# Output stage rebuilt on 64×64 PE tiles, Newton chain on per-image 32×32 tiles, and stores moved from the ACT queue to the SP queue

A Trainium2 kernel in raw Bass, reviewed for correctness before it was run.

## The reference

~~~python
import numpy as np
import jax
import jax.numpy as jnp
def _softmax(x, axis=-1):
    return jax.nn.softmax(x, axis=axis)
def _gelu(x):
    return jax.nn.gelu(x, approximate=True)
def _silu(x):
    return jax.nn.silu(x)
def _sigmoid(x):
    return jax.nn.sigmoid(x)
def _layernorm(x, axis=-1, eps=1e-05):
    m = jnp.mean(x, axis=axis, keepdims=True)
    v = jnp.var(x, axis=axis, keepdims=True)
    return (x - m) / jnp.sqrt(v + eps)
def _scatter_add(tgt, idx, src, axis=0):
    return tgt.at[idx].add(src)
def _segment_sum(src, seg, n):
    return jax.ops.segment_sum(src, seg, n)
kernel_name = 'mk_conv_seq_d1_conv_nchw512_r2_243efe'
def setup_inputs(seed: int=0):
    np.random.seed(seed)
    _w = jnp.asarray
    def _rec_inputs():
        import jax
        import jax.numpy as jnp
        _gk = jax.random.key(seed)
        x = -9.26e-05 + 0.9999 * jax.random.normal(jax.random.fold_in(_gk, 1), (32, 256, 48, 48), jnp.float32)
        return x
    x = _rec_inputs()
    def _L0_conv_setup():
        import jax, jax.numpy as jnp
        import numpy as np
        G = 32
        EPS = 1e-05
        N_ITER = 10
        def isqrt_newton_schulz(A, num_iters):
            B, dim, _ = A.shape
            normA = jnp.linalg.norm(A.reshape(B, -1), axis=1)[:, None, None]
            Y = A / normA
            I = jnp.eye(dim, dtype=A.dtype)[None]
            Z = jnp.broadcast_to(I, A.shape)
            for _ in range(num_iters):
                T = 0.5 * (3.0 * I - Z @ Y)
                Y = Y @ T
                Z = T @ Z
            return Z / jnp.sqrt(normA)
        key = jax.random.key(seed)
        kx, kw, kb = jax.random.split(key, 3)
        x = jax.random.normal(kx, (32, 256, 48, 48), dtype=jnp.float32)
        weight1 = jnp.eye(G, dtype=jnp.float32)[None] + 0.01 * jax.random.normal(kw, (1, G, G), dtype=jnp.float32)
        bias1 = 0.01 * jax.random.normal(kb, (1, G, 1), dtype=jnp.float32)
        return {'x': x, 'weight1': weight1, 'bias1': bias1}
    _L0_conv_all = _L0_conv_setup()
    _L0_conv_in = {k: v for k, v in _L0_conv_all.items() if k in ('weight1', 'bias1')}
    del _L0_conv_all
    return {'x': x, 'L0_conv_weight1': _L0_conv_in['weight1'], 'L0_conv_bias1': _L0_conv_in['bias1']}
def reference(x, L0_conv_weight1, L0_conv_bias1):
    import jax
    import jax.numpy as jnp
    def _L0_conv_ref(x, weight1, bias1):
        import jax, jax.numpy as jnp
        import numpy as np
        G = 32
        EPS = 1e-05
        N_ITER = 10
        def isqrt_newton_schulz(A, num_iters):
            B, dim, _ = A.shape
            normA = jnp.linalg.norm(A.reshape(B, -1), axis=1)[:, None, None]
            Y = A / normA
            I = jnp.eye(dim, dtype=A.dtype)[None]
            Z = jnp.broadcast_to(I, A.shape)
            for _ in range(num_iters):
                T = 0.5 * (3.0 * I - Z @ Y)
                Y = Y @ T
                Z = T @ Z
            return Z / jnp.sqrt(normA)
        N, C, H, W = x.shape
        x1 = x.reshape(N, C // G, G, H, W).transpose(0, 2, 1, 3, 4).reshape(N, G, -1)
        mean = x1.mean(-1, keepdims=True)
        xc = x1 - mean
        M = xc.shape[2]
        cov = xc @ xc.transpose(0, 2, 1) / M + EPS * jnp.eye(G, dtype=x.dtype)
        decorr = isqrt_newton_schulz(cov, N_ITER)
        y = weight1 @ decorr @ xc + bias1
        return y.reshape(N, G, C // G, H, W).transpose(0, 2, 1, 3, 4).reshape(N, C, H, W)
    def _gn(v, G=32, eps=1e-05):
        B_, C_, H_, W_ = v.shape
        g = v.reshape(B_, G, C_ // G, H_, W_)
        m = jnp.mean(g, axis=(2, 3, 4), keepdims=True)
        s = jnp.var(g, axis=(2, 3, 4), keepdims=True)
        return ((g - m) / jnp.sqrt(s + eps)).reshape(v.shape)
    def _ln_c(v, eps=1e-06):
        m = jnp.mean(v, axis=1, keepdims=True)
        s = jnp.var(v, axis=1, keepdims=True)
        return (v - m) / jnp.sqrt(s + eps)
    def _ln_t(v, eps=1e-05):
        m = jnp.mean(v, axis=-1, keepdims=True)
        s = jnp.var(v, axis=-1, keepdims=True)
        return (v - m) / jnp.sqrt(s + eps)
    def _to_tokens(v):
        B_, C_, H_, W_ = v.shape
        return v.reshape(B_, C_, H_ * W_).transpose(0, 2, 1)
    def _from_tokens(t, like):
        B_, C_, H_, W_ = like.shape
        return t.transpose(0, 2, 1).reshape(B_, C_, H_, W_)
    x = _L0_conv_ref(x, L0_conv_weight1, L0_conv_bias1)
    return x
_drawn_inputs = setup_inputs
def setup_inputs(seed=0):
    import zlib
    import numpy as np
    out = dict(_drawn_inputs(seed))
    spreads = {}
    factors = {'L0_conv_bias1': 5.583}
    for name, (base, spread) in spreads.items():
        noise = np.random.default_rng([zlib.crc32(name.encode()), seed]).standard_normal(out[name].shape)
        drawn = base * np.exp(spread * noise) if base else spread * noise
        out[name] = jnp.asarray(drawn.astype(out[name].dtype))
    for name, factor in factors.items():
        out[name] = (out[name] * factor).astype(out[name].dtype)
    return out
~~~

## The kernel before

This version passed the check below.

~~~python
from contextlib import ExitStack
import concourse.bass as bass
from concourse import mybir
FP32 = mybir.dt.float32
FP32R = mybir.dt.float32r
ALU = mybir.AluOpType
ACT = mybir.ActivationFunctionType
AX = mybir.AxisListType
IMAGES, CHANNELS, PIXELS = 32, 256, 48 * 48
G = 32
P = 128
BLOCKS = P // G
HALVES = CHANNELS // P
SAMPLES = CHANNELS // G * PIXELS
EPS = 1e-5
NEWTON = 10
PAIR = 2
PAIRS = IMAGES // PAIR
SLOTS = 8
PERIOD = SLOTS // PAIR
Q = PAIR * G
SHIFT_PIXELS = PIXELS // 2
PIECES = 3
PIECE = PIXELS // PIECES
IMAGE_PIECES = HALVES * PIECES
TILES = PIECE // G
TILE = G + 4
SHIFT_AT = 1
CENTRE_PARTS = 2
CENTRES = HALVES * CENTRE_PARTS
FILL = 2
BANK = 512
GATHER, NORM, NEXT_0 = 0, 1, 2
FOLD = NEXT_0 + 1 + 2 * (NEWTON - 1)
SPREAD = FOLD + 1
STEPS = SPREAD + 1
ASIDE = NEXT_0 + 8
EXTRA = [int(ASIDE <= t < ASIDE + 4) for t in range(STEPS)]
DVE_OPS = [m + e for m, e in zip([4, 5] + [1] * (STEPS - 3) + [2], EXTRA)]
DVE_TOTAL = sum(DVE_OPS)
PLACES = [1, 2] + list(range(4, STEPS + 2))
FLAT = PAIR * IMAGE_PIECES
STEP_AT = {place: t for t, place in enumerate(PLACES)}
assert PLACES[-1] == 2 * FLAT
def works(*places):
    return [[(w[0], *map(int, w[1:].split("."))) for w in place.split()] for place in places]
BULK = works("", "T1.0", "T1.1", "", "T1.2", "T1.3 T1.4",
             "T1.5", "T1.6", "T1.7", "T1.8", "T1.9 E0", "T1.10",
             "T1.11 T2.0", "T2.1", "T2.2", "T2.3", "T2.4", "T2.5",
             "T2.6", "T2.7", "T2.8", "T2.9", "E1", "T2.10 T2.11")
CENTRE_AT = (1, 2, 3, 4)
FILL_SCALAR = {(0, 0): [(2, "sum")], (0, 1): [(2, (0, 1))], (0, 2): [(2, (2, 3))], (0, 3): [(3, "sum")],
               (1, 0): [(3, (0,))], (1, 1): [(3, (1,))], (1, 2): [(3, (2,))], (1, 3): [(3, (3,))],
               (1, 4): [(4, "sum")], (1, 5): [(4, (0, 1))], (1, 6): [(4, (2,))], (1, 7): [(4, (3,)), (5, "sum")],
               (1, 10): [(5, (0, 1))], (1, 11): [(5, (2, 3))]}
FILL_SHIFT = {(0, 2): 1, (0, 7): 2, (1, 0): 3, (1, 5): 4, (1, 10): 5}
C_COV, C_REST, C_OUTER, C_NORM = 0, G, G + 4, 2 * G + 4
C_PRODUCT, C_NEXT, C_SPREAD, C_OFFSET = 0, 2 * Q, 2 * Q, 0
def dve_after(step):
    return sum(DVE_OPS[:step + 1])
def dve_needed(step):
    return dve_after(step - 1) - EXTRA[step - 1]
def whiten(nc, x, weight, bias, out):
    x_v = x.rearrange("n (h p) a b -> n p h (a b)", h=HALVES)
    out_v = out.rearrange("n (h p) a b -> n p h (a b)", h=HALVES)
    ctx = ExitStack()
    with ctx:
        def sb(name, shape, dt=FP32):
            return ctx.enter_context(nc.sbuf_tensor(name, shape, dt))
        def pb(name, shape):
            return ctx.enter_context(nc.psum_tensor(name, shape, FP32))
        def sem(name):
            return ctx.enter_context(nc.semaphore(name))
        xs = [sb(f"image{i}", [P, HALVES, PIXELS]) for i in range(SLOTS)]
        xt = [sb(f"transposed{i}", [P, TILES, TILE]) for i in range(IMAGE_PIECES)]
        junk = sb("junk", [P, SHIFT_PIXELS], mybir.dt.bfloat16)
        eye = sb("eye", [P, P])
        eye_col = sb("eye_col", [P, G])
        mean_col = sb("mean_col", [P, G])
        shift_mat = sb("shift_mat", [P, P])
        blocks = sb("blocks", [P, BLOCKS, G])
        pick = sb("pick", [Q, PAIR, BLOCKS, G])
        eps_eye = sb("eps_eye", [Q, G])
        blocks2 = sb("blocks2", [Q, PAIR, G])
        eye15 = sb("eye15", [Q, 2, Q])
        w_nat = sb("w_nat", [P, G])
        w_t = sb("w_t", [P, G])
        b_col = sb("b_col", [P, 1])
        shift_sum = sb("shift_sum", [P, 2])
        shift = sb("shift", [P, 2])
        stats = sb("stats", [P, 2, PAIR, G + 1])
        d_col = sb("d_col", [Q, 1])
        d_mask = sb("d_mask", [Q, PAIR])
        outer = sb("outer", [Q, G])
        cov = sb("cov", [Q, G])
        cov_sq = sb("cov_sq", [Q, G])
        col_all = sb("col", [P, 11])
        yz_all = sb("yz", [P, 2, Q])
        tu_all = sb("tu", [P, 2, Q])
        col, yz, tu = col_all[0:Q, :], yz_all[0:Q], tu_all[0:Q]
        folded = sb("folded", [Q, BLOCKS, G])
        apply_w = sb("apply_w", [P, 2, PAIR, BLOCKS, G])
        y_bias = sb("y_bias", [P, 2, PAIR])
        credits = sb("credits", [P, 24])
        ROW, ROOT, RECIP, TWICE, HALF_RN, HALF_ROOT, RECIP2, QUOTIENT, RSQ = (col[:, i:i + 1] for i in range(9))
        cov_ps = pb("cov_ps", [P, 2, BANK])
        y_ps = pb("y_ps", [P, 2, 2, BANK])
        chain_ps = pb("chain_ps", [P, BANK])
        shift_ps = pb("shift_ps", [P, BANK])
        consts_in = sem("consts_in")
        first_in = sem("first_in")
        loaded = [[sem(f"loaded{i}_{h}") for h in range(HALVES)] for i in range(SLOTS)]
        stored = [[sem(f"stored{i}_{h}") for h in range(HALVES)] for i in range(SLOTS)]
        eye_ready = sem("eye_ready")
        setup_pool = sem("setup_pool")
        setup_dve = sem("setup_dve")
        shift_mat_ready = sem("shift_mat_ready")
        consts_ready = sem("consts_ready")
        summed = sem("summed")
        shift_ready = sem("shift_ready")
        shift_copied = sem("shift_copied")
        centred = sem("centred")
        transposed = sem("transposed")
        cov_done = sem("cov_done")
        cov_read = sem("cov_read")
        chain_pe = sem("chain_pe")
        chain_dve = sem("chain_dve")
        chain_act = sem("chain_act")
        y_done = sem("y_done")
        y_read = sem("y_read")
        block = ctx.enter_context(nc.Block())
        def exists(r, c):
            return not isinstance(r, int) or 0 <= c < PAIRS
        def image(r, c, i):
            return PAIR * PERIOD * r + PAIR * c + i
        def slot_of(c, i):
            return PAIR * (c % PERIOD) + i
        def later(c, i, d):
            return c + (i + d) // PAIR, (i + d) % PAIR
        def filling(r, c):
            return isinstance(r, int) and c < FILL
        def places(r, c):
            for f in range(FLAT):
                for m in range(2):
                    if f == 0 and m == 0:
                        t, pair = STEP_AT[2 * FLAT], c - 2
                    else:
                        t, pair = STEP_AT.get(2 * f + m), c - 1
                    yield f, m, t if exists(r, pair) else None, pair
        def output_at(c, f):
            pair, flat = (c - 2, f - 1) if f else (c - 3, FLAT - 1)
            return pair, flat // IMAGE_PIECES, flat % IMAGE_PIECES
        def phases(eng, phase):
            for c in range(PAIRS + 3):
                phase(0, c)
        def evenly(r, c):
            return isinstance(r, int) and c >= PAIRS
        def by_piece(r, c, i):
            return isinstance(r, int) and (c, i) == (PAIRS - 1, PAIR - 1)
        @block.sync
        def _(sp):
            for n in range(SLOTS):
                for h in range(HALVES):
                    a = 0
                    if n == h == 0:
                        a = SHIFT_PIXELS
                        sp.dma_start(xs[n][:, h, 0:a], x_v[n, :, h, 0:a]).then_inc(first_in, 16)
                    sp.dma_start(xs[n][:, h, a:], x_v[n, :, h, a:]).then_inc(loaded[n][h], 16)
                if n == PAIR - 1:
                    for b in range(BLOCKS):
                        sp.dma_start(w_nat[G * b:G * (b + 1), :], weight[0]).then_inc(consts_in, 16)
                        sp.dma_start(b_col[G * b:G * (b + 1), :], bias[0]).then_inc(consts_in, 16)
            for r in range(IMAGES // SLOTS - 1):
                for n in range(SLOTS):
                    for h in range(HALVES):
                        sp.wait_ge(stored[n][h], 16 * r + 16)
                        src = x_v[SLOTS * r + SLOTS + n, :, h, :]
                        sp.dma_start(xs[n][:, h, :], src).then_inc(loaded[n][h], 16)
        @block.gpsimd
        def _(pool):
            nc.gpsimd.memset(eye[:], 0.0).then_inc(setup_pool, 1)
            pool.wait_ge(setup_pool, 1)
            nc.gpsimd.affine_select(out=eye[:], in_=eye[:], compare_op=ALU.not_equal, fill=1.0, base=0,
                                    pattern=[[-1, P]], channel_multiplier=1).then_inc(eye_ready, 1)
        @block.scalar
        def _(act):
            def sum_shift(r, c, i):
                n = image(r, c, i)
                if isinstance(n, int) and n == 0:
                    act.wait_ge(first_in, 16)
                else:
                    act.wait_ge(loaded[slot_of(c, i)][0], 16 * (r + c // PERIOD) + 16)
                nc.scalar.activation(junk[:], xs[slot_of(c, i)][:, 0, 0:SHIFT_PIXELS], ACT.Identity,
                                     accum_out=shift_sum[:, i:i + 1]).then_inc(summed, 1)
            def centre(r, c, i, k):
                n = image(r, c, i)
                h, o = k // CENTRE_PARTS, k % CENTRE_PARTS * (PIXELS // CENTRE_PARTS)
                if k == 0:
                    act.wait_ge(shift_ready, n + 1)
                    nc.scalar.copy(shift[:, i:i + 1], shift_ps[:, 0:1]).then_inc(shift_copied, 1)
                    act.wait_ge(shift_copied, n + 1 + 1)
                part = xs[slot_of(c, i)][:, h, o:o + PIXELS // CENTRE_PARTS]
                if not (isinstance(n, int) and n == k == 0):
                    act.wait_ge(loaded[slot_of(c, i)][h], 16 * (r + c // PERIOD) + 16)
                nc.scalar.activation(part, part, ACT.Identity, bias=shift[:, i:i + 1]).then_inc(centred, 1)
            def output(r, c, i, q, even):
                m = IMAGE_PIECES * image(r, c, i) + q
                h, o = q // PIECES, q % PIECES * PIECE
                if i == 0 and q == 0:
                    act.wait_ge(chain_dve, DVE_TOTAL * (PERIOD * r + c) + DVE_TOTAL)
                act.wait_ge(y_done, m + 1)
                slot = xs[slot_of(c, i)]
                if even:
                    src = y_ps[:, q % 2, :, 0:PIECE // 2]
                    dst = slot[:, h, o:o + PIECE].rearrange("p (t s) -> p t s", t=2)
                else:
                    src = y_ps[:, q % 2].rearrange("p t s -> p (t s)")[:, 0:PIECE]
                    dst = slot[:, h, o:o + PIECE]
                nc.scalar.activation(dst, src, ACT.Identity,
                                     bias=y_bias[:, c % 2, i:i + 1]).then_inc(y_read, 1)
                if by_piece(r, c, i):
                    act.wait_ge(y_read, m + 1 + 2)
                    act.dma_start(out_v[image(r, c, i), :, h, o:o + PIECE], slot[:, h, o:o + PIECE]).then_inc(
                        stored[slot_of(c, i)][h], 16)
                elif q % PIECES == PIECES - 1:
                    act.wait_ge(y_read, m + 1 + 2)
                    n = image(r, c, i)
                    dst = out_v[n, :, h, :] if isinstance(n, int) else out_v[bass.ds(n, 1), :, h, :].rearrange("o p s -> p (o s)")
                    act.dma_start(dst, slot[:, h, :]).then_inc(stored[slot_of(c, i)][h], 16)
            def root(r, c, half):
                s = PERIOD * r + c
                if half:
                    act.wait_ge(chain_dve, DVE_TOTAL * s + dve_after(NORM))
                    nc.scalar.activation(HALF_ROOT, HALF_RN, ACT.Sqrt, scale=0.5).then_inc(chain_act, 1)
                else:
                    act.wait_ge(chain_pe, STEPS * s + NORM + 1)
                    nc.scalar.activation(ROOT, chain_ps[0:Q, C_NORM:C_NORM + 1], ACT.Sqrt).then_inc(chain_act, 1)
            def phase(r, c):
                for f in range(FLAT):
                    i, q = f // IMAGE_PIECES, f % IMAGE_PIECES
                    if f in (1, 2) and exists(r, c - 1):
                        root(r, c - 1, f == 2)
                    done = output_at(c, f)
                    if exists(r, done[0]):
                        output(r, *done, evenly(r, c))
                    ahead = later(c, i, 2)
                    if filling(r, c):
                        for n, what in FILL_SCALAR.get((c, f), []):
                            if what == "sum":
                                sum_shift(0, n // PAIR, n % PAIR)
                            else:
                                for k in what:
                                    centre(0, n // PAIR, n % PAIR, k)
                    elif exists(r, ahead[0]):
                        if q == 0:
                            sum_shift(r, *ahead)
                        for k, at in enumerate(CENTRE_AT):
                            if q == at:
                                centre(r, *ahead, k)
            for i in range(PAIR):
                sum_shift(0, 0, i)
                for k in range(CENTRES):
                    centre(0, 0, i, k)
            phases(act, phase)
            for n in range(SLOTS):
                for h in range(HALVES):
                    stores = IMAGES // SLOTS + (PIECES - 1 if n == SLOTS - 1 else 0)
                    act.wait_ge(stored[n][h], 16 * stores)
        @block.vector
        def _(dve):
            done = [0]
            def then(ins):
                done[0] += 1
                ins.then_inc(setup_dve, 1)
                dve.wait_ge(setup_dve, done[0])
            dve.wait_ge(eye_ready, 1)
            for b in range(BLOCKS):
                rows = slice(G * b, G * (b + 1))
                then(nc.vector.tensor_copy(eye_col[rows, :], eye[rows, rows]))
            for b in range(BLOCKS):
                then(nc.vector.tensor_scalar(shift_mat[:, G * b:G * (b + 1)], eye_col[:],
                                             -1.0 / (BLOCKS * SHIFT_PIXELS), None, ALU.mult))
            ahead = [shift_copied, shift_mat_ready] + [cov_read, y_read] * 2 + [cov_done] * IMAGE_PIECES
            for i, free in enumerate(ahead):
                nc.vector.memset(credits[:, i:i + 1], 0.0).then_inc(free, 1)
            for padded in (col_all, yz_all, blocks):
                then(nc.vector.memset(padded[:], 0.0))
            then(nc.vector.memset(tu_all[:], 0.0))
            for b in range(BLOCKS):
                then(nc.vector.memset(blocks[G * b:G * (b + 1), b, :], 1.0))
            for tiles in xt:
                then(nc.vector.memset(tiles[:, :, G:G + 1], 1.0))
            def transpose(r, c, i, k):
                q, part = k // 2, k % 2
                h, o = q // PIECES, q % PIECES
                a = PIECE // 2 * part
                of_half = PIECE * o + a
                if of_half % (PIXELS // CENTRE_PARTS) == 0:
                    dve.wait_ge(centred, CENTRES * image(r, c, i) + CENTRE_PARTS * h + of_half // (PIXELS // CENTRE_PARTS) + 1)
                if part == 0:
                    dve.wait_ge(cov_done, IMAGE_PIECES * image(r, c, i) + q + 1)
                dst = xt[q][:, TILES // 2 * part:TILES // 2 * (part + 1), 0:G]
                nc.vector.transpose(dst, xs[slot_of(c, i)][:, h, of_half:of_half + PIECE // 2]).then_inc(transposed, 1)
            def covariance_out(r, c, i):
                n = image(r, c, i)
                dve.wait_ge(cov_done, IMAGE_PIECES * (n + 1) + IMAGE_PIECES)
                nc.vector.tensor_copy(stats[:, c % 2, i, :], cov_ps[:, i, 0:G + 1]).then_inc(cov_read, 1)
            def diagonal(dst, src, n, rows, count):
                return nc.vector.tensor_tensor(
                    dst, src.unsqueeze(2).to_broadcast([rows, n, count, G]),
                    blocks[0:rows, 0:count, :].unsqueeze(1).to_broadcast([rows, n, count, G]), ALU.mult)
            def chain(r, c, t):
                s = PERIOD * r + c
                at = [dve_after(t - 1) if t else 0]
                dve.wait_ge(chain_pe, STEPS * s + t + 1)
                def link(ins):
                    at[0] += 1
                    ins.then_inc(chain_dve, 1)
                    dve.wait_ge(chain_dve, DVE_TOTAL * s + at[0])
                product = chain_ps[0:Q, C_PRODUCT:C_PRODUCT + 2 * Q].rearrange("p (m g) -> p m g", m=2)
                following = chain_ps[0:Q, C_NEXT:C_NEXT + 2 * Q].rearrange("p (m g) -> p m g", m=2)
                if t == GATHER:
                    link(nc.vector.tensor_copy(d_col[:], chain_ps[0:Q, C_REST:C_REST + 1]))
                    link(nc.vector.scalar_tensor_tensor(out=outer[:], in0=chain_ps[0:Q, C_OUTER:C_OUTER + G],
                                                        scalar=d_col[:, 0:1], in1=eps_eye[:],
                                                        op0=ALU.mult, op1=ALU.subtract))
                    link(nc.vector.scalar_tensor_tensor(out=cov[:], in0=chain_ps[0:Q, C_COV:C_COV + G], scalar=1.0,
                                                        in1=outer[:], op0=ALU.mult, op1=ALU.subtract))
                    link(nc.vector.scalar_tensor_tensor(out=cov_sq[:], in0=cov[:], scalar=1.0, in1=cov[:],
                                                        op0=ALU.mult, op1=ALU.mult, accum_out=ROW))
                elif t == NORM:
                    dve.wait_ge(chain_act, 2 * s + 1)
                    link(nc.vector.reciprocal(RECIP, ROOT))
                    link(nc.vector.scalar_tensor_tensor(out=TWICE, in0=chain_ps[0:Q, C_NORM:C_NORM + 1], scalar=RECIP,
                                                        in1=ROOT, op0=ALU.mult, op1=ALU.add))
                    link(nc.vector.reciprocal(HALF_RN, TWICE))
                    link(nc.vector.scalar_tensor_tensor(
                        out=yz[:, 0, :].rearrange("p (b g) -> p b g", b=PAIR),
                        in0=cov[:].unsqueeze(1).to_broadcast([Q, PAIR, G]), scalar=HALF_RN, in1=blocks2[:],
                        op0=ALU.mult, op1=ALU.mult))
                    link(nc.vector.scalar_tensor_tensor(
                        out=yz[:, 1, :], in0=yz[:, 0, :], scalar=-0.5, in1=eye15[:, 0, :], op0=ALU.mult, op1=ALU.add))
                elif t == NEXT_0:
                    link(nc.vector.tensor_copy(yz[:, 0, :], following[:, 0, :]))
                elif t < FOLD and (t - NEXT_0) % 2 == 1:
                    first = 1 if t == FOLD - 2 else 0
                    link(nc.vector.scalar_tensor_tensor(out=tu[:, first:2], in0=product[:, first:2], scalar=-0.5,
                                                        in1=eye15[:, first:2], op0=ALU.mult, op1=ALU.add))
                elif t < FOLD:
                    first = 1 if t == FOLD - 1 else 0
                    link(nc.vector.tensor_copy(yz[:, first:2], following[:, first:2]))
                elif t == FOLD:
                    link(nc.vector.tensor_scalar(
                        folded[:], chain_ps[0:Q, C_PRODUCT:C_PRODUCT + G].unsqueeze(1).to_broadcast([Q, BLOCKS, G]),
                        RSQ, None, ALU.mult))
                else:
                    if exists(r, c - 2):
                        dve.wait_ge(y_read, IMAGE_PIECES * image(r, c - 1, 0) + 2)
                    spread = chain_ps[:, C_SPREAD:C_SPREAD + PAIR * G].rearrange("p (i g) -> p i g", i=PAIR)
                    link(diagonal(apply_w[:, c % 2], spread, PAIR, P, BLOCKS))
                    link(nc.vector.tensor_scalar(y_bias[:, c % 2, :], chain_ps[:, C_OFFSET:C_OFFSET + PAIR], -1.0,
                                                 b_col[:, 0:1], ALU.mult, ALU.add))
                if t == ASIDE:
                    link(nc.vector.tensor_scalar(d_mask[:], blocks[0:Q, 0:PAIR, 0], d_col[:, 0:1], None, ALU.mult))
                elif t == ASIDE + 1:
                    dve.wait_ge(chain_act, 2 * s + 2)
                    link(nc.vector.reciprocal(RECIP2, HALF_ROOT))
                elif t == ASIDE + 2:
                    link(nc.vector.tensor_scalar(QUOTIENT, RECIP2, HALF_RN, 0.5, ALU.mult, ALU.mult))
                elif t == ASIDE + 3:
                    link(nc.vector.tensor_tensor(RSQ, QUOTIENT, HALF_ROOT, ALU.add))
            def phase(r, c):
                for f, m, t, pair in places(r, c):
                    if t is not None:
                        chain(r, pair, t)
                    for kind, n, *what in BULK[2 * f + m]:
                        target = later(c, 0, n)
                        if not exists(r, target[0]):
                            continue
                        if kind == "E":
                            covariance_out(r, *target)
                        else:
                            transpose(r, *target, *what)
            for k in range(2 * IMAGE_PIECES):
                transpose(0, 0, 0, k)
            then(nc.vector.tensor_scalar(mean_col[:], eye_col[:], 1.0 / SAMPLES, None, ALU.mult))
            then(nc.vector.tensor_scalar(eps_eye[:], eye_col[0:Q, :], EPS, None, ALU.mult))
            for b in range(BLOCKS):
                for i in range(PAIR):
                    then(nc.vector.tensor_copy(pick[:, i, b, :], eye[0:Q, G * i:G * (i + 1)]))
            then(nc.vector.tensor_scalar(blocks2[:], blocks[0:Q, 0:PAIR, :], 2.0, None, ALU.mult))
            for m in range(2):
                then(nc.vector.tensor_scalar(eye15[:, m, :], eye[0:Q, 0:Q], 1.5, None, ALU.mult))
            dve.wait_ge(consts_in, 16 * 2 * BLOCKS)
            then(nc.vector.transpose(w_t[:], w_nat[:]))
            nc.vector.memset(credits[:, len(ahead):len(ahead) + 1], 0.0).then_inc(consts_ready, 1)
            phases(dve, phase)
        @block.tensor
        def _(pe):
            def shift_of(r, c, i):
                n = image(r, c, i)
                pe.wait_ge(summed, n + 1)
                pe.wait_ge(shift_copied, n + 1)
                nc.tensor.matmul(shift_ps[:, 0:1], shift_mat[:], shift_sum[:, i:i + 1],
                                 start=True, stop=True).then_inc(shift_ready, 1)
            def chain(r, c, t):
                s = PERIOD * r + c
                if t == GATHER:
                    pe.wait_ge(cov_read, PAIR * s + PAIR + 2)
                    if exists(r, c - 1):
                        pe.wait_ge(chain_dve, DVE_TOTAL * s)
                    for i in range(PAIR):
                        rows = slice(G * i, G * (i + 1))
                        sums = stats[:, c % 2, i, :]
                        nc.tensor.matmul(chain_ps[rows, C_COV:C_COV + G + 1], mean_col[:], sums, start=True, stop=True)
                        ins = nc.tensor.matmul(chain_ps[rows, C_OUTER:C_OUTER + G], sums[:, G:G + 1].to_broadcast([P, G]),
                                               mean_col[:], start=True, stop=True)
                    ins.then_inc(chain_pe, 1)
                    return
                pe.wait_ge(chain_dve, DVE_TOTAL * s + dve_needed(t))
                y_d, z_d = yz_all[:, 0, :], yz_all[:, 1, :]
                if t == NORM:
                    ins = nc.tensor.matmul(chain_ps[0:Q, C_NORM:C_NORM + 1], blocks[:, 0:PAIR, :].rearrange("p b g -> p (b g)"),
                                           col_all[:, 0:1], start=True, stop=True)
                elif t == NEXT_0:
                    ins = nc.tensor.matmul(chain_ps[0:Q, C_NEXT:C_NEXT + Q], y_d, z_d, start=True, stop=True)
                elif t < FOLD and (t - NEXT_0) % 2 == 1:
                    if t != FOLD - 2:
                        nc.tensor.matmul(chain_ps[0:Q, C_PRODUCT:C_PRODUCT + Q], z_d, y_d, start=True, stop=True)
                    ins = nc.tensor.matmul(chain_ps[0:Q, C_PRODUCT + Q:C_PRODUCT + 2 * Q], y_d, z_d, start=True, stop=True)
                elif t < FOLD:
                    if t != FOLD - 1:
                        nc.tensor.matmul(chain_ps[0:Q, C_NEXT:C_NEXT + Q], y_d, tu_all[:, 0, :], start=True, stop=True)
                    ins = nc.tensor.matmul(chain_ps[0:Q, C_NEXT + Q:C_NEXT + 2 * Q], z_d, tu_all[:, 1, :], start=True, stop=True)
                elif t == FOLD:
                    ins = nc.tensor.matmul(chain_ps[0:Q, C_PRODUCT:C_PRODUCT + G], z_d, w_t[:], start=True, stop=True)
                else:
                    for i in range(PAIR):
                        at = C_SPREAD + G * i
                        nc.tensor.matmul(chain_ps[:, at:at + G], pick[:, i, :, :].rearrange("p b g -> p (b g)"),
                                         folded[:, 0, :], start=True, stop=True)
                    ins = nc.tensor.matmul(chain_ps[:, C_OFFSET:C_OFFSET + PAIR],
                                           folded[:].rearrange("p b g -> p (b g)"), d_mask[:],
                                           start=True, stop=True)
                ins.then_inc(chain_pe, 1)
            def covariance(r, c, i, q, part):
                n = image(r, c, i)
                if q == 0 and part == 0:
                    pe.wait_ge(cov_read, n + 1)
                pe.wait_ge(transposed, 2 * (IMAGE_PIECES * n + q) + 1 + part)
                for t in range(TILES // 2 * part, TILES // 2 * (part + 1)):
                    rows = slice(G * (t % BLOCKS), G * (t % BLOCKS + 1))
                    ins = nc.tensor.matmul(cov_ps[rows, i, 0:G + 1], xt[q][:, t, 0:G], xt[q][:, t, 0:G + 1],
                                           start=q == 0 and t < BLOCKS, stop=q == IMAGE_PIECES - 1 and t >= TILES - BLOCKS)
                if part == 1:
                    ins.then_inc(cov_done, 1)
            def output(r, c, i, q, part, even):
                if part == 0:
                    if i == 0 and q == 0:
                        pe.wait_ge(chain_dve, DVE_TOTAL * (PERIOD * r + c) + DVE_TOTAL)
                    pe.wait_ge(y_read, IMAGE_PIECES * image(r, c, i) + q + 1)
                h, o = q // PIECES, q % PIECES * PIECE
                bank = 1 - part
                a, z = BANK * bank, min(BANK * (bank + 1), PIECE)
                if even:
                    a, z = PIECE // 2 * bank, PIECE // 2 * (bank + 1)
                ins = nc.tensor.matmul(y_ps[:, q % 2, bank, 0:z - a], apply_w[:, c % 2, i, :, :].rearrange("p b g -> p (b g)"),
                                       xs[slot_of(c, i)][:, h, o + a:o + z], start=True, stop=True)
                if part == 1:
                    ins.then_inc(y_done, 1)
            def phase(r, c):
                for f, m, t, pair in places(r, c):
                    i, q = f // IMAGE_PIECES, f % IMAGE_PIECES
                    if exists(r, c):
                        covariance(r, c, i, q, m)
                    if m == 0 and filling(r, c) and (c, f) in FILL_SHIFT:
                        shift_of(0, FILL_SHIFT[c, f] // PAIR, FILL_SHIFT[c, f] % PAIR)
                    done = output_at(c, f)
                    if exists(r, done[0]):
                        output(r, *done, m, evenly(r, c))
                    if (c, f, m) == (1, 0, 0):
                        pe.wait_ge(consts_ready, 1)
                    if t is not None:
                        chain(r, pair, t)
                    ahead = later(c, i, 2)
                    if m == 1 and q == SHIFT_AT and exists(r, ahead[0]) and not filling(r, c):
                        shift_of(r, *ahead)
            pe.wait_ge(shift_mat_ready, 1)
            shift_of(0, 0, 0)
            phases(pe, phase)
def kernel(x, L0_conv_weight1, L0_conv_bias1):
    import numpy as np
    import concourse.bacc as bacc
    from concourse.bass_utils import run_bass_kernel_spmd
    nc = bacc.Bacc("TRN2", target_bir_lowering=False, num_devices=1)
    arrays = {"x": np.ascontiguousarray(x), "weight1": np.ascontiguousarray(L0_conv_weight1),
              "bias1": np.ascontiguousarray(L0_conv_bias1)}
    ins = [nc.dram_tensor(name, a.shape, mybir.dt.from_np(a.dtype), kind="ExternalInput").ap()
           for name, a in arrays.items()]
    out = nc.dram_tensor("y", arrays["x"].shape, FP32, kind="ExternalOutput").ap()
    whiten(nc, *ins, out)
    return run_bass_kernel_spmd(nc, [arrays], core_ids=[0]).results[0]["y"]
~~~

## The change

The output multiply stops streaming through a 128×128 block-diagonal matrix that is three quarters zeros. It uses four 64×64 PE tiles per piece instead, with the two pixel sections on the two partition halves of PSUM and the two 64-channel strips in separate banks. The Newton–Schulz chain keeps each image of a pair as a 32×32 block on its own row and column tile, so one product per step gives one factor that updates Y and Z together. ACT no longer issues or waits for stores. SP issues each store as two DMAs through a rearranged output view and interleaves the reloads of the image slots.

~~~diff
--- before.py
+++ after.py
@@ -29,8 +29,11 @@
 CENTRE_PARTS = 2
 CENTRES = HALVES * CENTRE_PARTS
 FILL = 2
 BANK = 512
+STRIPS = 2
+SECTION = PIXELS // STRIPS
+STRIP = SECTION // PIECES
 GATHER, NORM, NEXT_0 = 0, 1, 2
 FOLD = NEXT_0 + 1 + 2 * (NEWTON - 1)
 SPREAD = FOLD + 1
 STEPS = SPREAD + 1
@@ -54,16 +57,16 @@
                (1, 4): [(4, "sum")], (1, 5): [(4, (0, 1))], (1, 6): [(4, (2,))], (1, 7): [(4, (3,)), (5, "sum")],
                (1, 10): [(5, (0, 1))], (1, 11): [(5, (2, 3))]}
 FILL_SHIFT = {(0, 2): 1, (0, 7): 2, (1, 0): 3, (1, 5): 4, (1, 10): 5}
 C_COV, C_REST, C_OUTER, C_NORM = 0, G, G + 4, 2 * G + 4
-C_PRODUCT, C_NEXT, C_SPREAD, C_OFFSET = 0, 2 * Q, 2 * Q, 0
+C_PRODUCT, C_NEXT, C_SPREAD, C_OFFSET = 0, G, 2 * Q, 0
 def dve_after(step):
     return sum(DVE_OPS[:step + 1])
 def dve_needed(step):
     return dve_after(step - 1) - EXTRA[step - 1]
 def whiten(nc, x, weight, bias, out):
     x_v = x.rearrange("n (h p) a b -> n p h (a b)", h=HALVES)
-    out_v = out.rearrange("n (h p) a b -> n p h (a b)", h=HALVES)
+    out_v = out.rearrange("n (h b p) (j a) w -> n h j p b (a w)", h=HALVES, b=STRIPS, j=STRIPS)
     ctx = ExitStack()
     with ctx:
         def sb(name, shape, dt=FP32):
             return ctx.enter_context(nc.sbuf_tensor(name, shape, dt))
@@ -80,10 +83,9 @@
         shift_mat = sb("shift_mat", [P, P])
         blocks = sb("blocks", [P, BLOCKS, G])
         pick = sb("pick", [Q, PAIR, BLOCKS, G])
         eps_eye = sb("eps_eye", [Q, G])
-        blocks2 = sb("blocks2", [Q, PAIR, G])
-        eye15 = sb("eye15", [Q, 2, Q])
+        eye15 = sb("eye15", [Q, G])
         w_nat = sb("w_nat", [P, G])
         w_t = sb("w_t", [P, G])
         b_col = sb("b_col", [P, 1])
         shift_sum = sb("shift_sum", [P, 2])
@@ -94,18 +96,19 @@
         outer = sb("outer", [Q, G])
         cov = sb("cov", [Q, G])
         cov_sq = sb("cov_sq", [Q, G])
         col_all = sb("col", [P, 11])
-        yz_all = sb("yz", [P, 2, Q])
-        tu_all = sb("tu", [P, 2, Q])
-        col, yz, tu = col_all[0:Q, :], yz_all[0:Q], tu_all[0:Q]
+        col = col_all[0:Q, :]
+        yz = sb("yz", [Q, 2, G])
+        t_mat = sb("t_mat", [Q, G])
         folded = sb("folded", [Q, BLOCKS, G])
-        apply_w = sb("apply_w", [P, 2, PAIR, BLOCKS, G])
+        apply_w = sb("apply_w", [P, 2, PAIR, 2, G])
+        parity = sb("parity", [P, 2, G])
         y_bias = sb("y_bias", [P, 2, PAIR])
         credits = sb("credits", [P, 24])
         ROW, ROOT, RECIP, TWICE, HALF_RN, HALF_ROOT, RECIP2, QUOTIENT, RSQ = (col[:, i:i + 1] for i in range(9))
         cov_ps = pb("cov_ps", [P, 2, BANK])
-        y_ps = pb("y_ps", [P, 2, 2, BANK])
+        y_ps = pb("y_ps", [P, 2, STRIPS, BANK])
         chain_ps = pb("chain_ps", [P, BANK])
         shift_ps = pb("shift_ps", [P, BANK])
         consts_in = sem("consts_in")
         first_in = sem("first_in")
@@ -152,12 +155,8 @@
             return pair, flat // IMAGE_PIECES, flat % IMAGE_PIECES
         def phases(eng, phase):
             for c in range(PAIRS + 3):
                 phase(0, c)
-        def evenly(r, c):
-            return isinstance(r, int) and c >= PAIRS
-        def by_piece(r, c, i):
-            return isinstance(r, int) and (c, i) == (PAIRS - 1, PAIR - 1)
         @block.sync
         def _(sp):
             for n in range(SLOTS):
                 for h in range(HALVES):
@@ -169,14 +168,31 @@
                 if n == PAIR - 1:
                     for b in range(BLOCKS):
                         sp.dma_start(w_nat[G * b:G * (b + 1), :], weight[0]).then_inc(consts_in, 16)
                         sp.dma_start(b_col[G * b:G * (b + 1), :], bias[0]).then_inc(consts_in, 16)
-            for r in range(IMAGES // SLOTS - 1):
-                for n in range(SLOTS):
-                    for h in range(HALVES):
-                        sp.wait_ge(stored[n][h], 16 * r + 16)
-                        src = x_v[SLOTS * r + SLOTS + n, :, h, :]
-                        sp.dma_start(xs[n][:, h, :], src).then_inc(loaded[n][h], 16)
+            def store(n, h, q, strip):
+                sp.wait_ge(y_read, IMAGE_PIECES * n + PIECES * h + q + 1 + 2)
+                slot = xs[n % SLOTS][:, h, :].rearrange("p (b s) -> p b s", b=STRIPS)
+                for j in range(STRIPS):
+                    rows = slice(P // STRIPS * j, P // STRIPS * (j + 1))
+                    sp.dma_start(out_v[n, h, j, :, :, strip], slot[rows, :, strip]).then_inc(stored[n % SLOTS][h], 16)
+            def load_next(n, h):
+                sp.wait_ge(stored[n % SLOTS][h], 16 * STRIPS * (n // SLOTS) + 16 * STRIPS)
+                sp.dma_start(xs[n % SLOTS][:, h, :], x_v[n + SLOTS, :, h, :]).then_inc(loaded[n % SLOTS][h], 16)
+            for n in range(IMAGES):
+                for h in range(HALVES):
+                    if n == IMAGES - 1:
+                        for q in range(PIECES):
+                            store(n, h, q, slice(STRIP * q, STRIP * (q + 1)))
+                    else:
+                        store(n, h, PIECES - 1, slice(0, SECTION))
+                    before = HALVES * n + h - 1
+                    if 0 <= before and before // HALVES + SLOTS < IMAGES:
+                        load_next(before // HALVES, before % HALVES)
+            for n in range(SLOTS):
+                for h in range(HALVES):
+                    stores = IMAGES // SLOTS + (PIECES - 1 if n == SLOTS - 1 else 0)
+                    sp.wait_ge(stored[n][h], 16 * STRIPS * stores)
         @block.gpsimd
         def _(pool):
             nc.gpsimd.memset(eye[:], 0.0).then_inc(setup_pool, 1)
             pool.wait_ge(setup_pool, 1)
@@ -202,32 +218,17 @@
                 part = xs[slot_of(c, i)][:, h, o:o + PIXELS // CENTRE_PARTS]
                 if not (isinstance(n, int) and n == k == 0):
                     act.wait_ge(loaded[slot_of(c, i)][h], 16 * (r + c // PERIOD) + 16)
                 nc.scalar.activation(part, part, ACT.Identity, bias=shift[:, i:i + 1]).then_inc(centred, 1)
-            def output(r, c, i, q, even):
+            def output(r, c, i, q):
                 m = IMAGE_PIECES * image(r, c, i) + q
-                h, o = q // PIECES, q % PIECES * PIECE
                 if i == 0 and q == 0:
                     act.wait_ge(chain_dve, DVE_TOTAL * (PERIOD * r + c) + DVE_TOTAL)
                 act.wait_ge(y_done, m + 1)
-                slot = xs[slot_of(c, i)]
-                if even:
-                    src = y_ps[:, q % 2, :, 0:PIECE // 2]
-                    dst = slot[:, h, o:o + PIECE].rearrange("p (t s) -> p t s", t=2)
-                else:
-                    src = y_ps[:, q % 2].rearrange("p t s -> p (t s)")[:, 0:PIECE]
-                    dst = slot[:, h, o:o + PIECE]
-                nc.scalar.activation(dst, src, ACT.Identity,
+                slot = xs[slot_of(c, i)][:, q // PIECES, :].rearrange("p (b s) -> p b s", b=STRIPS)
+                strip = slice(STRIP * (q % PIECES), STRIP * (q % PIECES + 1))
+                nc.scalar.activation(slot[:, :, strip], y_ps[:, q % 2, :, 0:STRIP], ACT.Identity,
                                      bias=y_bias[:, c % 2, i:i + 1]).then_inc(y_read, 1)
-                if by_piece(r, c, i):
-                    act.wait_ge(y_read, m + 1 + 2)
-                    act.dma_start(out_v[image(r, c, i), :, h, o:o + PIECE], slot[:, h, o:o + PIECE]).then_inc(
-                        stored[slot_of(c, i)][h], 16)
-                elif q % PIECES == PIECES - 1:
-                    act.wait_ge(y_read, m + 1 + 2)
-                    n = image(r, c, i)
-                    dst = out_v[n, :, h, :] if isinstance(n, int) else out_v[bass.ds(n, 1), :, h, :].rearrange("o p s -> p (o s)")
-                    act.dma_start(dst, slot[:, h, :]).then_inc(stored[slot_of(c, i)][h], 16)
             def root(r, c, half):
                 s = PERIOD * r + c
                 if half:
                     act.wait_ge(chain_dve, DVE_TOTAL * s + dve_after(NORM))
@@ -241,9 +242,9 @@
                     if f in (1, 2) and exists(r, c - 1):
                         root(r, c - 1, f == 2)
                     done = output_at(c, f)
                     if exists(r, done[0]):
-                        output(r, *done, evenly(r, c))
+                        output(r, *done)
                     ahead = later(c, i, 2)
                     if filling(r, c):
                         for n, what in FILL_SCALAR.get((c, f), []):
                             if what == "sum":
@@ -261,12 +262,8 @@
                 sum_shift(0, 0, i)
                 for k in range(CENTRES):
                     centre(0, 0, i, k)
             phases(act, phase)
-            for n in range(SLOTS):
-                for h in range(HALVES):
-                    stores = IMAGES // SLOTS + (PIECES - 1 if n == SLOTS - 1 else 0)
-                    act.wait_ge(stored[n][h], 16 * stores)
         @block.vector
         def _(dve):
             done = [0]
             def then(ins):
@@ -282,11 +279,10 @@
                                              -1.0 / (BLOCKS * SHIFT_PIXELS), None, ALU.mult))
             ahead = [shift_copied, shift_mat_ready] + [cov_read, y_read] * 2 + [cov_done] * IMAGE_PIECES
             for i, free in enumerate(ahead):
                 nc.vector.memset(credits[:, i:i + 1], 0.0).then_inc(free, 1)
-            for padded in (col_all, yz_all, blocks):
+            for padded in (col_all, blocks):
                 then(nc.vector.memset(padded[:], 0.0))
-            then(nc.vector.memset(tu_all[:], 0.0))
             for b in range(BLOCKS):
                 then(nc.vector.memset(blocks[G * b:G * (b + 1), b, :], 1.0))
             for tiles in xt:
                 then(nc.vector.memset(tiles[:, :, G:G + 1], 1.0))
@@ -304,22 +300,18 @@
             def covariance_out(r, c, i):
                 n = image(r, c, i)
                 dve.wait_ge(cov_done, IMAGE_PIECES * (n + 1) + IMAGE_PIECES)
                 nc.vector.tensor_copy(stats[:, c % 2, i, :], cov_ps[:, i, 0:G + 1]).then_inc(cov_read, 1)
-            def diagonal(dst, src, n, rows, count):
-                return nc.vector.tensor_tensor(
-                    dst, src.unsqueeze(2).to_broadcast([rows, n, count, G]),
-                    blocks[0:rows, 0:count, :].unsqueeze(1).to_broadcast([rows, n, count, G]), ALU.mult)
             def chain(r, c, t):
                 s = PERIOD * r + c
                 at = [dve_after(t - 1) if t else 0]
                 dve.wait_ge(chain_pe, STEPS * s + t + 1)
                 def link(ins):
                     at[0] += 1
                     ins.then_inc(chain_dve, 1)
                     dve.wait_ge(chain_dve, DVE_TOTAL * s + at[0])
-                product = chain_ps[0:Q, C_PRODUCT:C_PRODUCT + 2 * Q].rearrange("p (m g) -> p m g", m=2)
-                following = chain_ps[0:Q, C_NEXT:C_NEXT + 2 * Q].rearrange("p (m g) -> p m g", m=2)
+                product = chain_ps[0:Q, C_PRODUCT:C_PRODUCT + G]
+                following = chain_ps[0:Q, C_NEXT:C_NEXT + 2 * G].rearrange("p (m g) -> p m g", m=2)
                 if t == GATHER:
                     link(nc.vector.tensor_copy(d_col[:], chain_ps[0:Q, C_REST:C_REST + 1]))
                     link(nc.vector.scalar_tensor_tensor(out=outer[:], in0=chain_ps[0:Q, C_OUTER:C_OUTER + G],
                                                         scalar=d_col[:, 0:1], in1=eps_eye[:],
@@ -333,20 +325,16 @@
                     link(nc.vector.reciprocal(RECIP, ROOT))
                     link(nc.vector.scalar_tensor_tensor(out=TWICE, in0=chain_ps[0:Q, C_NORM:C_NORM + 1], scalar=RECIP,
                                                         in1=ROOT, op0=ALU.mult, op1=ALU.add))
                     link(nc.vector.reciprocal(HALF_RN, TWICE))
+                    link(nc.vector.tensor_scalar(yz[:, 0, :], cov[:], HALF_RN, 2.0, ALU.mult, ALU.mult))
                     link(nc.vector.scalar_tensor_tensor(
-                        out=yz[:, 0, :].rearrange("p (b g) -> p b g", b=PAIR),
-                        in0=cov[:].unsqueeze(1).to_broadcast([Q, PAIR, G]), scalar=HALF_RN, in1=blocks2[:],
-                        op0=ALU.mult, op1=ALU.mult))
-                    link(nc.vector.scalar_tensor_tensor(
-                        out=yz[:, 1, :], in0=yz[:, 0, :], scalar=-0.5, in1=eye15[:, 0, :], op0=ALU.mult, op1=ALU.add))
+                        out=yz[:, 1, :], in0=yz[:, 0, :], scalar=-0.5, in1=eye15[:], op0=ALU.mult, op1=ALU.add))
                 elif t == NEXT_0:
                     link(nc.vector.tensor_copy(yz[:, 0, :], following[:, 0, :]))
                 elif t < FOLD and (t - NEXT_0) % 2 == 1:
-                    first = 1 if t == FOLD - 2 else 0
-                    link(nc.vector.scalar_tensor_tensor(out=tu[:, first:2], in0=product[:, first:2], scalar=-0.5,
-                                                        in1=eye15[:, first:2], op0=ALU.mult, op1=ALU.add))
+                    link(nc.vector.scalar_tensor_tensor(out=t_mat[:], in0=product, scalar=-0.5, in1=eye15[:],
+                                                        op0=ALU.mult, op1=ALU.add))
                 elif t < FOLD:
                     first = 1 if t == FOLD - 1 else 0
                     link(nc.vector.tensor_copy(yz[:, first:2], following[:, first:2]))
                 elif t == FOLD:
@@ -356,9 +344,10 @@
                 else:
                     if exists(r, c - 2):
                         dve.wait_ge(y_read, IMAGE_PIECES * image(r, c - 1, 0) + 2)
                     spread = chain_ps[:, C_SPREAD:C_SPREAD + PAIR * G].rearrange("p (i g) -> p i g", i=PAIR)
-                    link(diagonal(apply_w[:, c % 2], spread, PAIR, P, BLOCKS))
+                    link(nc.vector.tensor_tensor(apply_w[:, c % 2], spread.unsqueeze(2).to_broadcast([P, PAIR, 2, G]),
+                                                 parity[:].unsqueeze(1).to_broadcast([P, PAIR, 2, G]), ALU.mult))
                     link(nc.vector.tensor_scalar(y_bias[:, c % 2, :], chain_ps[:, C_OFFSET:C_OFFSET + PAIR], -1.0,
                                                  b_col[:, 0:1], ALU.mult, ALU.add))
                 if t == ASIDE:
                     link(nc.vector.tensor_scalar(d_mask[:], blocks[0:Q, 0:PAIR, 0], d_col[:, 0:1], None, ALU.mult))
@@ -382,16 +371,15 @@
                         else:
                             transpose(r, *target, *what)
             for k in range(2 * IMAGE_PIECES):
                 transpose(0, 0, 0, k)
+            then(nc.vector.tensor_tensor(parity[:], blocks[:, 0:2, :], blocks[:, 2:4, :], ALU.add))
             then(nc.vector.tensor_scalar(mean_col[:], eye_col[:], 1.0 / SAMPLES, None, ALU.mult))
             then(nc.vector.tensor_scalar(eps_eye[:], eye_col[0:Q, :], EPS, None, ALU.mult))
             for b in range(BLOCKS):
                 for i in range(PAIR):
                     then(nc.vector.tensor_copy(pick[:, i, b, :], eye[0:Q, G * i:G * (i + 1)]))
-            then(nc.vector.tensor_scalar(blocks2[:], blocks[0:Q, 0:PAIR, :], 2.0, None, ALU.mult))
-            for m in range(2):
-                then(nc.vector.tensor_scalar(eye15[:, m, :], eye[0:Q, 0:Q], 1.5, None, ALU.mult))
+            then(nc.vector.tensor_scalar(eye15[:], eye_col[0:Q, :], 1.5, None, ALU.mult))
             dve.wait_ge(consts_in, 16 * 2 * BLOCKS)
             then(nc.vector.transpose(w_t[:], w_nat[:]))
             nc.vector.memset(credits[:, len(ahead):len(ahead) + 1], 0.0).then_inc(consts_ready, 1)
             phases(dve, phase)
@@ -417,24 +405,26 @@
                                                mean_col[:], start=True, stop=True)
                     ins.then_inc(chain_pe, 1)
                     return
                 pe.wait_ge(chain_dve, DVE_TOTAL * s + dve_needed(t))
-                y_d, z_d = yz_all[:, 0, :], yz_all[:, 1, :]
                 if t == NORM:
                     ins = nc.tensor.matmul(chain_ps[0:Q, C_NORM:C_NORM + 1], blocks[:, 0:PAIR, :].rearrange("p b g -> p (b g)"),
                                            col_all[:, 0:1], start=True, stop=True)
-                elif t == NEXT_0:
-                    ins = nc.tensor.matmul(chain_ps[0:Q, C_NEXT:C_NEXT + Q], y_d, z_d, start=True, stop=True)
-                elif t < FOLD and (t - NEXT_0) % 2 == 1:
-                    if t != FOLD - 2:
-                        nc.tensor.matmul(chain_ps[0:Q, C_PRODUCT:C_PRODUCT + Q], z_d, y_d, start=True, stop=True)
-                    ins = nc.tensor.matmul(chain_ps[0:Q, C_PRODUCT + Q:C_PRODUCT + 2 * Q], y_d, z_d, start=True, stop=True)
-                elif t < FOLD:
-                    if t != FOLD - 1:
-                        nc.tensor.matmul(chain_ps[0:Q, C_NEXT:C_NEXT + Q], y_d, tu_all[:, 0, :], start=True, stop=True)
-                    ins = nc.tensor.matmul(chain_ps[0:Q, C_NEXT + Q:C_NEXT + 2 * Q], z_d, tu_all[:, 1, :], start=True, stop=True)
-                elif t == FOLD:
-                    ins = nc.tensor.matmul(chain_ps[0:Q, C_PRODUCT:C_PRODUCT + G], z_d, w_t[:], start=True, stop=True)
+                elif t <= FOLD:
+                    for i in range(PAIR):
+                        rows = slice(G * i, G * (i + 1))
+                        y, z, factor = yz[rows, 0, :], yz[rows, 1, :], t_mat[rows, :]
+                        if t == NEXT_0:
+                            ins = nc.tensor.matmul(chain_ps[rows, C_NEXT:C_NEXT + G], y, z, start=True, stop=True)
+                        elif t == FOLD:
+                            ins = nc.tensor.matmul(chain_ps[rows, C_PRODUCT:C_PRODUCT + G], z, w_t[rows, :], start=True, stop=True)
+                        elif (t - NEXT_0) % 2 == 1:
+                            ins = nc.tensor.matmul(chain_ps[rows, C_PRODUCT:C_PRODUCT + G], z, y, start=True, stop=True)
+                        elif t == FOLD - 1:
+                            ins = nc.tensor.matmul(chain_ps[rows, C_NEXT + G:C_NEXT + 2 * G], factor, z, start=True, stop=True)
+                        else:
+                            ins = nc.tensor.matmul(chain_ps[rows, C_NEXT:C_NEXT + 2 * G], factor,
+                                                   yz[rows].rearrange("p m g -> p (m g)"), start=True, stop=True)
                 else:
                     for i in range(PAIR):
                         at = C_SPREAD + G * i
                         nc.tensor.matmul(chain_ps[:, at:at + G], pick[:, i, :, :].rearrange("p b g -> p (b g)"),
@@ -453,20 +443,20 @@
                     ins = nc.tensor.matmul(cov_ps[rows, i, 0:G + 1], xt[q][:, t, 0:G], xt[q][:, t, 0:G + 1],
                                            start=q == 0 and t < BLOCKS, stop=q == IMAGE_PIECES - 1 and t >= TILES - BLOCKS)
                 if part == 1:
                     ins.then_inc(cov_done, 1)
-            def output(r, c, i, q, part, even):
+            def output(r, c, i, q, part):
                 if part == 0:
                     if i == 0 and q == 0:
                         pe.wait_ge(chain_dve, DVE_TOTAL * (PERIOD * r + c) + DVE_TOTAL)
                     pe.wait_ge(y_read, IMAGE_PIECES * image(r, c, i) + q + 1)
-                h, o = q // PIECES, q % PIECES * PIECE
-                bank = 1 - part
-                a, z = BANK * bank, min(BANK * (bank + 1), PIECE)
-                if even:
-                    a, z = PIECE // 2 * bank, PIECE // 2 * (bank + 1)
-                ins = nc.tensor.matmul(y_ps[:, q % 2, bank, 0:z - a], apply_w[:, c % 2, i, :, :].rearrange("p b g -> p (b g)"),
-                                       xs[slot_of(c, i)][:, h, o + a:o + z], start=True, stop=True)
+                h = q // PIECES
+                a = SECTION * part + STRIP * (q % PIECES)
+                for b in range(STRIPS):
+                    rows = slice(P // STRIPS * b, P // STRIPS * (b + 1))
+                    out_rows = slice(P // STRIPS * part, P // STRIPS * (part + 1))
+                    ins = nc.tensor.matmul(y_ps[out_rows, q % 2, b, 0:STRIP], apply_w[rows, c % 2, i].rearrange("p k g -> p (k g)"),
+                                           xs[slot_of(c, i)][rows, h, a:a + STRIP], start=True, stop=True)
                 if part == 1:
                     ins.then_inc(y_done, 1)
             def phase(r, c):
                 for f, m, t, pair in places(r, c):
@@ -475,10 +465,11 @@
                         covariance(r, c, i, q, m)
                     if m == 0 and filling(r, c) and (c, f) in FILL_SHIFT:
                         shift_of(0, FILL_SHIFT[c, f] // PAIR, FILL_SHIFT[c, f] % PAIR)
                     done = output_at(c, f)
-                    if exists(r, done[0]):
-                        output(r, *done, m, evenly(r, c))
+                    if m == 1 and exists(r, done[0]):
+                        output(r, *done, 0)
+                        output(r, *done, 1)
                     if (c, f, m) == (1, 0, 0):
                         pe.wait_ge(consts_ready, 1)
                     if t is not None:
                         chain(r, pair, t)
~~~

## The check

The check is the build for the chip, then a run in the instruction-level simulator with its race detector on. The run must end, and the outputs must be finite and agree with the reference within bounds. The ways it can end:

A. it passes
B. a data race: two accesses to the same memory (SBUF, PSUM or DRAM) that nothing orders, a PSUM bank conflict among them
C. a semaphore race: a wait that different increments can meet, or an increment or clear that is not ordered with a wait and can change what the wait sees
D. deadlock or hang: instructions wait on each other for ever, whether the build finds the cycle, the simulator stops, or the run times out
E. NaN or inf turns up in an output or on the way
F. wrong values: finite, but they differ from the reference by more than the check allows
G. a read of memory that was never written or still holds another tile's data, or an access out of bounds
H. the build refuses the kernel: no space, an operand or instruction that the hardware rules do not allow, or a check of the builder such as low-precision accumulation
I. the chip stops the program with an error

## The review, before the run

**Output layout.** The `xs` rows 64b..64b+63, at pixels `SECTION * part + STRIP * (q % PIECES)`, go to `y_ps[out_rows, q % 2, b, 0:STRIP]`. So PSUM partition 64j+c' with free index b holds channel 64b+c' of pixel section j. ACT copies this to `slot[:, :, strip]`, and `out_v` is `n h j p b (a w)` with 24·48 = 1152 = SECTION. The indices agree. `apply_w` is `spread` times `parity`, and `parity[p,k]` is 1 where (p//32)%2 == k, which gives the right 64×64 block diagonal. `y_bias` depends only on p%32, and 64j+c' leaves that unchanged.

**In-place write.** Piece q reads columns 384·(q%3) of both sections and ACT writes exactly those columns. `y_done` fires after the last of the four matmuls, and matmuls finish in program order. No later piece reads those columns.

**PSUM.** Row tile 0 always writes bank b=0 and row tile 64 always writes bank b=1. The two parts write different quadrants. So no two row tiles meet in one bank × quadrant, which the Trainium skill's PSUM page names as a collision. In the chain, tiles (0,0) and (32,32) share a bank but use different quadrants. N=384 fits a bank. `y_read` starts at 2, and PE waits for m+1, so piece m-2 has left the buffer.

**Chain.** `C_PRODUCT` covers columns 0–31, and `C_NEXT` covers 32–95 as Y then Z. PE at step t+1 waits for the main DVE link of step t. `DVE_OPS` still matches: NORM has five links, each middle step has one main link and SPREAD has two. FOLD = 21 is odd relative to NEXT_0, but `t == FOLD` is tested first. `yz` and `t_mat` need no zero fill because every matmul now reads only the 32 written rows. `w_t` holds W transposed in each 32-row block, so `w_t[rows, :]` is correct.

**Numerics.** The new step forms T = 1.5I − 0.5·ZᵀY, then Tᵀ[Y Z]. This makes the Z update 1.5Z − 0.5·YZZ in place of ZYZ. For commuting matrices the two are equal. For other rounding errors, the linearised symmetric part has factors 1 and 0.5−0.5r, where r is a ratio of square-rooted eigenvalues. With 18432 samples of 32 variables the covariance eigenvalues lie near 0.92–1.09, so r is below about 1.09 and that factor is near zero. Antisymmetric errors grow roughly linearly over ten steps, from about 1e-7. That is safe for this input, though not for an ill-conditioned one.

**SP ordering, the place that deserves the least trust.** Loads now sit behind stores in one in-order queue. For pair p, image 2p+9 half 1 is loaded after `store(2p+2, 0)`, that is after flat 2 of pair p+1, at phase p+3, f=3. ACT first needs that half at phase p+3, f=9 (`CENTRE_AT` entry 3 of i=1). The f=3 output needs the SPREAD of pair p+1, which PE and DVE run at f=0 of that phase. PE's shift for image 2p+9 comes at f=7. Image 2p+9 half 0 loads after flat 11 at f=0 and is used at f=6. There is no cycle.

**Counts.** Each ordinary half adds 32 to `stored`, and `load_next` waits for 32·(n//8)+32, the total of all increments then outstanding. Stores of image n+8 come later on the same queue. The final waits are 128 for most slots. Slot 7 waits for 192, which is 3·32 + 3·2·16. Reloads cover images 8–31 once each. The store wait `6n+3h+q+3` includes the two credits.

**Reuse of `xs`.** Before a reload, `y_read` orders PE reads and ACT writes, and `stored` orders both store DMAs. DVE transposes precede the covariance through `transposed`. The j=0 and j=1 stores interleave in DRAM but share no byte.

**PE order.** Moving both parts to m=1 leaves the place of `y_done` unchanged. SPREAD at f=0, m=0 needs only outputs of pair c−4.

**Operands.** `lhsT` and `rhs` start on the same partition (0, 32 or 64) everywhere. Each DVE instruction has at most one PSUM tensor input. `parity` is built before `consts_ready`. The remaining doubt is the builder's view of FP32 row tiles.

Chances: A 0.86, B 0.04, C 0.02, D 0.02, E 0.005, F 0.025, G 0.01, H 0.015, I 0.005.

Forecast: A

## The result

The version passed the check. It also gave the right result on a Trainium2 chip.

## Why

Nothing was run with a part left out, so the reasons come from the code. The pass and the correct chip result agree with them.

**Row tiles and PSUM banks.** Each output piece issues four 64×64 matmuls to `y_ps[out_rows, q % 2, b, 0:STRIP]`. Input rows 64b go to bank b, and section `part` goes to partitions 64·part. Each bank × quadrant of `y_ps` therefore sees one row tile only. Had the bank index been `part`, both strips of a section would have shared one bank and the same partitions. The second matmul, with `start=True`, would then have replaced the first, and two row tiles could have collided (not run).

**In-place output.** ACT overwrites columns that PE has just read. Piece q reads strip 384·(q % 3) of both sections on all 128 rows, and ACT writes the same set through `slot[:, :, strip]`. The increment of `y_done` sits on the last of the four matmuls, and matmuls complete in program order. An increment on part 0 would have let ACT overwrite part 1's input (not run).

**Layout of the stores.** Partition 64j+c', free block b, holds channel 64b+c' of section j. The view `"n (h b p) (j a) w -> n h j p b (a w)"` names the same axes, and 24·48 equals `SECTION`. Swapping `b` and `j` would give finite but misplaced output (not run).

**Shared `stored` semaphores.** Each store is now two DMAs that add to the semaphore of its half. `load_next` waits for `16 * STRIPS * (n // SLOTS) + 16 * STRIPS`, which is every increment issued so far on that semaphore. The next stores to that slot come later in the same queue. Without the factor `STRIPS`, the first wait would be 16, which parts of both stores can meet together, and a reload could overwrite bytes still being stored. The last waits also agree: 4·32 = 128 for slots 0 to 6 and 3·32 + 3·2·16 = 192 for slot 7.

**One SP queue.** A load now stands behind a store wait. Every reloaded half has the same slack, six values of f; take image 2p+9 half 1. It is loaded after `store(2p+2, 0)`, whose last piece is output at phase p+3, f=3. ACT first needs that half at f=9 of the same phase. The output at f=3 needs nothing from that load, so no cycle forms through it. Putting `load_next` several halves later would remove this slack (not run).

**Chain without zero fill.** `yz` and `t_mat` are never cleared. Each matmul from `NEXT_0` to `FOLD` reads only `yz[rows, ...]`, `t_mat[rows, :]` and `w_t[rows, :]`. NORM writes both halves of `yz`, and `t_mat` is written at step 3 before step 4 reads it. `col_all` keeps its memset, because the NORM matmul still contracts over all 128 rows. Without it, that matmul would read rows that were never written (not run).

**Chain counts.** NORM still makes five links, and every middle step one main link. `dve_needed` therefore still releases PE after the link that reads `chain_ps`. The extra links at `ASIDE` do not touch PSUM.

**Numerics.** The code forms T = 1.5I − 0.5·ZᵀY and applies Tᵀ to Y and Z together. For symmetric commuting Y and Z this equals the reference step. Here the covariance is close to the identity, and ten steps stay within bounds.

The evidence does not settle how near the error came to the bound, nor how the new update behaves on an ill-conditioned covariance.

## On a chip

A simulator pass alone leaves open whether concurrent row tiles collide in PSUM, since the check names PSUM bank conflicts but nothing shown says that this covers two row tiles of TensorE; the Trainium skill's PSUM page reports such collisions as measured on trn2, sometimes with silently wrong sums. Here the chip run gave the right result, which agrees with the separate banks in the code, though it is one reported result and other timings are not run.

## The review in hindsight

The forecast was right. Two steps decided it. One was the bank argument, "Row tile 0 always writes bank b=0 and row tile 64 always writes bank b=1". The other was the SP trace, which places the load of image 2p+9 half 1 at f=3 and its first use at f=9. Both were worked from the index expressions and the loop order. The semaphore totals of 128 and 192 were also counted out correctly.

There is one small flaw. The Z update is given as "1.5Z − 0.5·YZZ". The code's `factor` is the stationary operand, so the product is 1.5Z − 0.5·YᵀZZ. The transpose makes no difference for symmetric matrices, but the review's next claim, that antisymmetric errors grow linearly, depends on it. The conclusion is unaffected.

The doubt left over FP32 row tiles in the build was closed only by the result.

## What to carry to other kernels

When a matmul is split into row tiles, write down the bank × quadrant of every output tile and check that no two row tiles of one tiling mode share one bank × quadrant with no wait or explicit drain between them. When one store becomes several DMAs in flight together on one semaphore, every wait for them must ask for the full total of the increments up to and including theirs, the closing waits included. When loads and stores move into one in-order queue, take each load, find the last event its queue position waits for, and check that this event needs nothing from the load. When zero fills are dropped, confirm that every remaining read covers written rows only.
